# A change to a kernel

A Trainium2 kernel in raw Bass. Each change is traced through the code before it is run; then its result is given, and at the end why.

## The inputs

From the reference program:

~~~python
kernel_name = 'mk_sandwich_d1_jaxref_r4_3895c6'
_drawn_inputs = setup_inputs
def setup_inputs(seed: int=0):
    np.random.seed(seed)
    _w = jnp.asarray
    def _L0_attn_setup():
        import jax, jax.numpy as jnp
        import numpy as np
        import math
        B, S, D = (4, 512, 256)
        H = 16
        HD = D // H
        DL = 64
        LAMBDA_DECAY = 0.01
        key = jax.random.key(seed)
        ks = jax.random.split(key, 8)
        sc = lambda fan_in: 1.0 / math.sqrt(fan_in)
        return {'x': jax.random.normal(ks[0], (B, S, D), dtype=jnp.float32), 'W_q': jax.random.normal(ks[1], (D, D), dtype=jnp.float32) * sc(D), 'W_k': jax.random.normal(ks[2], (D, D), dtype=jnp.float32) * sc(D), 'W_v': jax.random.normal(ks[3], (D, D), dtype=jnp.float32) * sc(D), 'W_o': jax.random.normal(ks[4], (D, D), dtype=jnp.float32) * sc(D), 'W_down_kv': jax.random.normal(ks[5], (D, DL), dtype=jnp.float32) * sc(D), 'W_up_k': jax.random.normal(ks[6], (DL, D), dtype=jnp.float32) * sc(DL), 'W_up_v': jax.random.normal(ks[7], (DL, D), dtype=jnp.float32) * sc(DL)}
    _L0_attn_in = _L0_attn_setup()
    def _L0_ffn_setup():
        import jax, jax.numpy as jnp
        import numpy as np
        HIDDEN = 256
        N_ROUTED = 16
        N_SHARED = 2
        TOP_K = 2
        MID_R = HIDDEN // 4
        MID_S = HIDDEN // 2
        key = jax.random.key(seed)
        ks = jax.random.split(key, 8)
        s = 0.02
        return {'x': jax.random.normal(ks[0], (2, 256, HIDDEN), dtype=jnp.float32), 'router_w': jax.random.normal(ks[1], (HIDDEN, N_ROUTED), dtype=jnp.float32) * s, 'wg_r': jax.random.normal(ks[2], (N_ROUTED, HIDDEN, MID_R), dtype=jnp.float32) * s, 'wu_r': jax.random.normal(ks[3], (N_ROUTED, HIDDEN, MID_R), dtype=jnp.float32) * s, 'wd_r': jax.random.normal(ks[4], (N_ROUTED, MID_R, HIDDEN), dtype=jnp.float32) * s, 'wg_s': jax.random.normal(ks[5], (N_SHARED, HIDDEN, MID_S), dtype=jnp.float32) * s, 'wu_s': jax.random.normal(ks[6], (N_SHARED, HIDDEN, MID_S), dtype=jnp.float32) * s, 'wd_s': jax.random.normal(ks[7], (N_SHARED, MID_S, HIDDEN), dtype=jnp.float32) * s}
    _L0_ffn_in = _L0_ffn_setup()
    _d = {'L0_attn_x': _L0_attn_in['x'], 'L0_attn_W_q': _L0_attn_in['W_q'], 'L0_attn_W_k': _L0_attn_in['W_k'], 'L0_attn_W_v': _L0_attn_in['W_v'], 'L0_attn_W_o': _L0_attn_in['W_o'], 'L0_attn_W_down_kv': _L0_attn_in['W_down_kv'], 'L0_attn_W_up_k': _L0_attn_in['W_up_k'], 'L0_attn_W_up_v': _L0_attn_in['W_up_v'], 'L0_ffn_router_w': _L0_ffn_in['router_w'], 'L0_ffn_wg_r': _L0_ffn_in['wg_r'], 'L0_ffn_wu_r': _L0_ffn_in['wu_r'], 'L0_ffn_wd_r': _L0_ffn_in['wd_r'], 'L0_ffn_wg_s': _L0_ffn_in['wg_s'], 'L0_ffn_wu_s': _L0_ffn_in['wu_s'], 'L0_ffn_wd_s': _L0_ffn_in['wd_s']}
    _x0 = _d['L0_attn_x']
    _d['L0_attn_x'] = jax.random.normal(jax.random.fold_in(jax.random.key(seed), 1), (2, 2048, 256), dtype=_x0.dtype)
    del _x0
    return _d
def setup_inputs(seed=0):
    import zlib
    import numpy as np
    out = dict(_drawn_inputs(seed))
    spreads = {}
    factors = {}
    for name, (base, spread) in spreads.items():
        noise = np.random.default_rng([zlib.crc32(name.encode()), seed]).standard_normal(out[name].shape)
        drawn = base * np.exp(spread * noise) if base else spread * noise
        out[name] = jnp.asarray(drawn.astype(out[name].dtype))
    for name, factor in factors.items():
        out[name] = (out[name] * factor).astype(out[name].dtype)
    return out
~~~

## The kernel

This version passes the check below. Parts that the changes do not touch are left out, as marked.

~~~python
import numpy as np
import concourse.bass as bass
from concourse import mybir
from contextlib import ExitStack
F32 = mybir.dt.float32
U32 = mybir.dt.uint32
I32 = mybir.dt.int32
BF16 = mybir.dt.bfloat16
ALU = mybir.AluOpType
ACT = mybir.ActivationFunctionType
AX = mybir.AxisListType
P = 128
B, S, D = 2, 2048, 256
T = B * S
H, HD = 16, 16
LAT = 64
DECAY = 0.01
KD = D // P
STRIP = 32
KT = S // P
CH = 512
QC = S // CH
CT = CH // P
NB = T // CH
NE, MR = 16, 64
NSH, MS = 2, 128
HT = (NSH * MS + NE * MR) // P
EPT = P // MR
# ... lines 29 to 34 stand in the diff
    with ctx:
        sb = lambda n, s, d=F32: ctx.enter_context(nc.sbuf_tensor(n, s, d))
        sem = lambda n: ctx.enter_context(nc.semaphore(n))
        ident = sb("ident", [P, P])
        small = sb("small", [P, 1152])
        xT = sb("xT", [P, KD, T])
        V_all = sb("V_all", [P, B * H, KT, HD])
        decay = sb("decay", [P, 2, S])
        w_qk = sb("w_qk", [P, 2, KD, D])
        w_unit = sb("w_unit", [P, 2, KD, P])
        stack = sb("stack", [P, 2, 4, S], BF16)
        part = sb("part", [P, 2, 2, 3, CH], BF16)
        work = sb("work", [P, 13312])
        ps = ctx.enter_context(nc.psum_tensor("ps", [P, 8, CH], F32))
        dram = lambda n, s: nc.dram_tensor(n, s, F32, kind="Internal").ap()
        attn_dram = dram("attn_dram", [T, D])
        parts_dram = nc.dram_tensor("parts_dram", [4, 3, B * H, HD, S], BF16, kind="Internal").ap()
        common = dict(nc=nc, io=io, sb=sb, sem=sem, ident=ident, xT=xT, V_all=V_all, decay=decay, small=small,
                      w_qk=w_qk, w_unit=w_unit, stack=stack, part=part, work=work, ps=ps,
                      attn_dram=attn_dram, parts_dram=parts_dram)
        prologue(**common)
        attention(**common)
        router(**common)
        experts(**common)
def carve(t, at, *shape):
    n = int(np.prod(shape))
    v = t[:, at:at + n]
    names = "abcd"[:len(shape)]
# ... lines 63 to 69 stand in the diff
    w_kv = carve(work, 1536, KD, D)
    w_kvT = carve(work, 2048, KD, D)
    w_dn = carve(work, 2560, KD, LAT)
    w_uk = carve(work, 2688, D)
    w_uv = carve(work, 2944, D)
    w_cT = carve(work, 3200, D)
    w_veff = carve(work, 3456, KD, D)
    xin = carve(work, 4096, 4, CT, D)
    xn = carve(work, 8192, 2, CT, D)
    bn = carve(small, 0, NB, CT, 6)
    mv = carve(small, 192, NB, CT, 2)
# ... lines 81 to 92 stand in the diff
    with nc.Block() as block:
        @block.sync
        def _(sp):
            sp.dma_start(ident[:, :], io["c_ident"]).then_inc(ident_in, 16)
            for dst, name in ((w_k, "L0_attn_W_k"), (w_v, "L0_attn_W_v"), (w_dn, "L0_attn_W_down_kv"), (w_q, "L0_attn_W_q")):
# ... lines 98 to 129 stand in the diff
            for n in range(NB):
                dve.wait_ge(x_in[n % 4], 16 * (n // 4 + 1))
                for j in range(CT):
                    i = nc.vector.bn_stats(bn[:, n, j], xin[:, n % 4, j])
                i.then_inc(stats, 1)
                dve.wait_ge(stats, n + 1)
                for j in range(CT):
# ... lines 137 to 150 stand in the diff
            pe.wait_ge(kv_sum, 1)
            for k in range(KD):
                for i in range(KD):
                    m = nc.tensor.transpose(ps[:, 0, k * D + i * P:k * D + (i + 1) * P], w_kv[:, i, k * P:(k + 1) * P], ident[:, :])
            m.then_inc(kvT_ps, 1)
            pe.wait_ge(kvT_sb, 1)
            for k in range(KD):
                m = nc.tensor.matmul(ps[0:LAT, 1, 0:D], w_dn[:, k], w_kvT[:, k], start=k == 0, stop=k == KD - 1)
            m.then_inc(cT_ps, 1)
            pe.wait_ge(cT_sb, 1)
            for bank, up in ((2, w_uk), (3, w_uv)):
# ... lines 162 to 168 stand in the diff
                for k in range(KD):
# ... lines 170 to 194 stand in the diff
                for i in range(2):
                    act.wait_ge(v_ps, 2 * n + i + 1)
                    b, kt = divmod(n * CT + 2 * i, KT)
                    for j in range(2):
                        v = nc.scalar.copy(V_all[:, b * H:(b + 1) * H, kt + j], ps[:, 6 + i, j * D:(j + 1) * D].rearrange("p (h d) -> p h d", h=H))
                    v.then_inc(v_sb, 1)
def attention(nc, io, sb, sem, ident, xT, V_all, decay, small, w_qk, w_unit, stack, part, work, ps, attn_dram, parts_dram, **_):
    probs = carve(work, 0, 3, S)
    diag_s = carve(work, 6144, 2, S)
# ... lines 204 to 206 left out
    split = carve(work, 12288, 2, CH)
# ... lines 208 to 215 left out
    mrow3 = carve(small, 736, 3 * P // 2).bitcast(BF16).rearrange("p (i q) -> p i q", i=3)
    bound = carve(small, 928, 2)
    bound_new = carve(small, 930, 2)
    bound_all = carve(small, 932, 2)
    after_bd = carve(small, 934, 1)
    flags = carve(small, 936, B * H // 2 + 1).bitcast(I32)
    QL, QU, KL, KU = range(4)
    ACC = 6
    names = ("vg w proj_ps proj_free prep_link prep_sb sc_ps exp_done pv_done o_sb oT_ps rden_sb att_sb d_ps d_sb "
# ... lines 225 to 231 stand in the diff
    HALF = S // 2
    NHALF = 2 * NSTEP
    NPAIR = B * H // 2
    PPU = P // HD // 2
    ROWS = 6 * HD
    SCALE = 1.0 / D ** 0.5
    chunk = lambda c: slice(c * CH, (c + 1) * CH)
    def guarded(eng, slot, body, counts):
        eng.wait_ge(cst_in, 2 * 16)
# ... lines 241 to 267 left out
    def pairs(eng, pair):
        pair(0, True, True, False)
        with eng.Fori(1, NPAIR - PPU) as it:
            pair(it, True, False, False)
        with eng.Fori(NPAIR - PPU, NPAIR - 1) as it:
            pair(it, False, False, False)
        pair(NPAIR - 1, False, False, True)
    with nc.Block() as block:
        @block.sync
# ... lines 277 to 294 stand in the diff
                sp.dma_start(dst[bass.ds(it // (H // 2), 1), bass.ds(it % (H // 2), 1)].rearrange("b u p t d -> p (b u t) d"), att).then_inc(s_["att_out"], 16)
            def shift_rows(m, par):
                wait(sp, "mx_link", 4 * (m + 1))
                for q in (QL, QU):
# ... lines 299 to 311 stand in the diff
                    n = it * 2 + par
                    end = last and par
                    if not end:
# ... lines 315 to 327 stand in the diff
            store_att(NPAIR - 1)
            wait(sp, "att_out", 16 * NPAIR)
        @block.gpsimd
        def _(pool):
            prime(pool, "dg", "bd_all", "vg", "w", "att_out", "stk0", "stk1", "out0", "out1", "mx_rows")
            def values(m, par):
# ... lines 334 to 340 stand in the diff
            pool.wait_ge(vg_set, 2)
            values(0, 0)
            def bounds(slot):
                wait(pool, "bd", slot + 1)
                nc.gpsimd.tensor_tensor(after_bd, bound[:, 0:1], bound[:, 1:2], ALU.mult)
                nc.gpsimd.partition_all_reduce(bound_all, bound, P, bass.bass_isa.ReduceOp.max).then_inc(s_["bd_all"], 1)
            def place_diagonal(n, par, kt):
# ... lines 348 to 350 left out
                at = slice(kt * P, (kt + 1) * P)
                nc.gpsimd.tensor_tensor(probs[:, probs_of(par, kt), at], diag_s[:, par, at], ones, ALU.mult).then_inc(s_["dg"], 1)
            nc.gpsimd.memset(ones, 1.0).then_inc(vg_set, 1)
            pool.wait_ge(vg_set, 3)
            bounds(0)
            def pair(it, prep, first, last):
                for par in range(2):
                    n = it * 2 + par
# ... lines 359 to 365 stand in the diff
                            values(n + 1, 1 - par)
                        if kt == KT - 4 and par == 0:
                            bounds(it + 1)
            pairs(pool, pair)
        @block.vector
        def _(dve):
            prime(dve, *"proj_free prep_link prep_sb o_sb rden_sb att_sb d_sb mx_mul mx_red mx_all mx_neg mx_link mx_part z_add bd bd_link flag".split())
            def prepare(c, which, k, bank):
                at = slice(c * CH, (c + 1) * CH) if isinstance(c, int) else bass.ds(c * CH, CH)
                pt = part[:, which]
                wait(dve, "prep_sb", k)
                wait(dve, "proj_ps", k + 1)
                wait(dve, f"out{which}", k // 2 * 32)
                nc.vector.tensor_tensor(split[:, 0], ps[:, bank], decay[:, which, at], ALU.mult)
                nc.vector.tensor_tensor(split[:, 1], ps[:, bank], decay[:, 1 - which, at], ALU.mult)
                nc.vector.tensor_reduce(bound_new[:, which:which + 1], ps[:, bank], AX.X, ALU.max, apply_absolute_value=True).then_inc(s_["proj_free"], 1)
                wait(dve, "proj_free", k + 1)
                nc.vector.tensor_tensor(bound[:, which:which + 1], bound[:, which:which + 1], bound_new[:, which:which + 1], ALU.max)
                nc.vector.tensor_copy(pt[:, :, 0], split).then_inc(s_["prep_link"], 1)
                wait(dve, "prep_link", 3 * k + 1)
                nc.vector.tensor_tensor(split, split, pt[:, :, 0], ALU.subtract).then_inc(s_["prep_link"], 1)
                wait(dve, "prep_link", 3 * k + 2)
                nc.vector.tensor_copy(pt[:, :, 1], split).then_inc(s_["prep_link"], 1)
                wait(dve, "prep_link", 3 * k + 3)
                nc.vector.tensor_tensor(pt[:, :, 2], split, pt[:, :, 1], ALU.subtract).then_inc(s_["prep_sb"], 1)
            def set_flag(slot):
                wait(dve, "bd_all", slot + 1)
                nc.vector.tensor_tensor(bound_new[:, 0:1], bound_all[:, 0:1], bound_all[:, 1:2], ALU.mult).then_inc(s_["bd_link"], 1)
                wait(dve, "bd_link", slot + 1)
                at = flags[:, slot:slot + 1] if isinstance(slot, int) else flags[:, bass.ds(slot, 1)]
                nc.vector.tensor_scalar(at, bound_new[:, 0:1], SAFE, None, ALU.is_gt).then_inc(s_["flag"], 1)
            def normalise(m, par):
                wait(dve, "pv_done", (m + 1) * NSTEP)
                nc.vector.tensor_copy(O_sb, ps[:, ACC + par]).then_inc(s_["o_sb"], 1)
                wait(dve, "oT_ps", m + 1)
                oT = ps[:, ACC + par].rearrange("p (j c d) -> p j c d", j=CT, c=QC)
                nc.vector.reciprocal(rden, oT[:, :, :, HD]).then_inc(s_["rden_sb"], 1)
                wait(dve, "rden_sb", m + 1)
                if par == 0:
                    wait(dve, "att_out", m // 2 * 16)
                dst = att[:, :, par * HD:(par + 1) * HD].rearrange("p (c j) d -> p j c d", c=QC)
                nc.vector.tensor_tensor(dst, oT[:, :, :, 0:HD], rden.unsqueeze(3).to_broadcast([P, CT, QC, HD]),
                                        ALU.mult).then_inc(s_["att_sb"], 1)
            def diagonals(m, par, bank):
                if not isinstance(m, int) or m > 1:
                    wait(dve, "dg", (m - 1) * KT)
                for c in range(QC):
                    wait(dve, "d_ps", m * QC + c + 1)
                    nc.vector.tensor_tensor(diag_s[:, par, chunk(c)].rearrange("p (j m) -> p j m", m=P),
                                            ps[:, bank].rearrange("p (j m) -> p j m", m=P),
                                            dmask.unsqueeze(1).to_broadcast([P, CT, P]), ALU.mult).then_inc(s_["d_sb"], 1)
            def maxima(m, par, bank):
                for t in range(KT):
                    for kc in range(QC):
                        wait(dve, "mx_ps", m * (KT * QC) + t * QC + kc + 1)
                        if kc == t // CT:
                            blk = ps[:, bank, t % CT * P:(t % CT + 1) * P]
                            nc.vector.tensor_tensor(blk, blk, dmaskT, ALU.mult).then_inc(s_["mx_mul"], 1)
                            wait(dve, "mx_mul", m * KT + t + 1)
                        nc.vector.tensor_reduce(mpart[:, t, kc:kc + 1], ps[:, bank], AX.X, ALU.max).then_inc(s_["mx_red"], 1)
                wait(dve, "mx_red", (m + 1) * (KT * QC))
                nc.vector.tensor_reduce(mneg[:, 0:KT], mpart, AX.X, ALU.max).then_inc(s_["mx_all"], 1)
                wait(dve, "mx_all", m + 1)
                nc.vector.tensor_scalar(mneg[:, 0:KT], mneg[:, 0:KT], -1.0, None, ALU.mult).then_inc(s_["mx_neg"], 1)
# ... lines 430 to 436 left out
                wait(dve, "mx_link", 4 * m + 2)
                nc.vector.tensor_tensor(mleft[0:KT], mrow[0:KT], mrow3[0:KT, 0], ALU.subtract).then_inc(s_["mx_link"], 1)
                wait(dve, "mx_link", 4 * m + 3)
                nc.vector.tensor_copy(mrow3[0:KT, 1], mleft[0:KT]).then_inc(s_["mx_part"], 1)
                wait(dve, "mx_part", m + 1)
                nc.vector.tensor_tensor(mrow3[0:KT, 2], mleft[0:KT], mrow3[0:KT, 1], ALU.subtract).then_inc(s_["mx_link"], 1)
# ... lines 443 to 459 stand in the diff
            diagonals(0, 0, ACC + 1)
            guarded(dve, 0, lambda: maxima(0, 0, ACC + 1), counts)
            def pair(it, prep, first, last):
                for par in range(2):
                    n = it * 2 + par
                    idle = ACC + 1 - par
                    if not (first and par == 0):
# ... lines 467 to 475 stand in the diff
                    if not (last and par):
                        diagonals(n + 1, 1 - par, idle)
                        guarded(dve, it + par, lambda: maxima(n + 1, 1 - par, idle), counts)
            pairs(dve, pair)
            normalise(B * H - 1, 1)
        @block.tensor
        def _(pe):
            prime(pe, *"proj_ps sc_ps pv_done oT_ps d_ps mx_ps mxT_ps z_ps".split())
            def project(at, which, bank):
                for k in range(KD):
                    m = nc.tensor.matmul(ps[:, bank], w_unit[:, which, k], xT[:, k, at:at + CH] if isinstance(at, int) else xT[:, k, bass.ds(at, CH)],
                                         start=k == 0, stop=k == KD - 1)
                m.then_inc(s_["proj_ps"], 1)
# ... lines 489 to 502 left out
            def transposes(m, par):
                wait(pe, "o_sb", m + 1)
                for j in range(CT):
                    i = nc.tensor.transpose(ps[:, ACC + par, j * P:(j + 1) * P], O_sb[:, j * P:(j + 1) * P], ident[:, :])
                i.then_inc(s_["oT_ps"], 1)
# ... lines 508 to 513 left out
            def maxima(m, par, bank):
                for t in range(KT):
                    for kc in range(QC):
# ... lines 517 to 520 left out
                        for a, z, q, k in ((lo, mid, QL, KL), (mid, hi, QU, KU)):
                            if a < z:
                                i = nc.tensor.matmul(ps[:, bank, a - lo:z - lo], stack[0:ROWS, par, q, t * P:(t + 1) * P],
                                                     stack[0:ROWS, par, k, a:z], start=True, stop=True)
                        i.then_inc(s_["mx_ps"], 1)
                wait(pe, "mx_neg", m + 1)
                nc.tensor.transpose(ps[:, bank, 0:P], mneg, ident[:, :]).then_inc(s_["mxT_ps"], 1)
                wait(pe, "mx_link", 4 * m + 1)
                wait(pe, "mx_rows", (m + 1) * (6 * 16))
                for c in range(QC):
                    if c:
# ... lines 532 to 550 stand in the diff
                for par in range(2):
                    n = it * 2 + par
                    idle = ACC + 1 - par
                    end = last and par
                    wait(pe, "vg", n + 1)
                    for s in range(NSTEP):
                        scores(par, n, s, 0)
                        if s >= 2:
                            products(par, n, s - 2)
                        elif not (first and par == 0):
                            products(1 - par, n - 1, NSTEP - 2 + s)
                        scores(par, n, s, 1)
                        if s == 2 and not (first and par == 0):
                            transposes(n - 1, 1 - par)
# ... lines 565 to 585 stand in the diff
                    if not end:
                        wait(pe, "d_sb", (n + 2) * QC)
                        guarded(pe, it + par, lambda: maxima(n + 1, 1 - par, idle), counts)
            pairs(pe, pair)
            for s in (NSTEP - 2, NSTEP - 1):
                products(1, B * H - 1, s)
            transposes(B * H - 1, 1)
        @block.scalar
        def _(act):
            prime(act, "exp_done", "dexp")
            def pair(it, prep, first, last):
                for par in range(2):
# ... lines 598 to 600 left out
                    nc.scalar.activation(diag_s[:, par], diag_s[:, par], ACT.Exp, scale=SCALE).then_inc(s_["dexp"], 1)
                    for s in range(NSTEP):
                        for half in range(2):
# ... lines 604 to 606 left out
                            src = ps[:, half_of(s, half):half_of(s, half) + 2].rearrange("p a b -> p (a b)")
# ... lines 608 to 618 left out
def router(nc, io, sem, ident, xT, V_all, decay, small, w_qk, w_unit, stack, part, work, ps, attn_dram, **_):
# ... lines 620 to 626 left out
    xn = carve(work, 6144, CT, D)
# ... lines 628 to 636 left out
    mhalf, neg_mean, shift2 = carve(small, 80, CT), carve(small, 84, CT), carve(small, 88, CT)
# ... lines 638 to 648 left out
    s_ = {n: sem("r_" + n) for n in names}
    wait = lambda eng, name, v: eng.wait_ge(s_[name], v + PRIME)
    prime = lambda eng, *ns: [eng.sem_inc(s_[n], PRIME) for n in ns]
    a_in, xr_in, c_in = [sem(f"a_in{i}") for i in range(2)], [sem(f"xr_in{i}") for i in range(2)], sem("c_in")
    aT_ps, y_ps, dve_c, ve1, rs1, x1_sb, ve2, rs2, sh2, xn_sb = (sem(n) for n in (
        "aT_ps", "y_ps", "dve_c", "ve1", "rs1", "x1_sb", "ve2", "rs2", "sh2", "xn_sb"))
    top_c, lsub_sb, ex_sb, comb_sb, comb_ps, comb_out, pool_set = (sem(n) for n in (
        "top_c", "lsub_sb", "ex_sb", "comb_sb", "comb_ps", "comb_out", "pool_set"))
    ffn_in = sem("ffn_in")
# ... lines 658 to 673 left out
    with nc.Block() as block:
        @block.sync
        def _(sp):
            sp.dma_start(at_in[:, 0], a_dram[:, 0]).then_inc(a_in[0], 16)
            sp.dma_start(w_o, io["L0_attn_W_o"].rearrange("(k p) n -> p k n", p=P)).then_inc(c_in, 16)
            sp.dma_start(x_in[:, 0], x_dram[:, 0]).then_inc(xr_in[0], 16)
            sp.dma_start(at_in[:, 1], a_dram[:, 1]).then_inc(a_in[1], 16)
            sp.dma_start(w_r, io["L0_ffn_router_w"].rearrange("(k p) n -> p k n", p=P)).then_inc(c_in, 16)
            sp.dma_start(iota, io["c_iota"]).then_inc(c_in, 16)
            sp.dma_start(sel_f, io["c_sel"]).then_inc(c_in, 16)
            sp.dma_start(x_in[:, 1], x_dram[:, 1]).then_inc(xr_in[1], 16)
            rows = lambda w: w.rearrange("(k p) m -> p k m", p=P)
            def reload(n, par):
                sp.wait_ge(aT_ps, n + 1)
                sp.dma_start(at_in[:, par], a_dram[:, bass.ds(n + 2, 1)].rearrange("p o j d -> p (o j) d")).then_inc(a_in[par], 16)
                sp.wait_ge(x1_sb, n + 1)
                sp.dma_start(x_in[:, par], x_dram[:, bass.ds(n + 2, 1)].rearrange("p o j d -> p (o j) d")).then_inc(xr_in[par], 16)
            def expert_weights(i, first, count):
                r, s = ("L0_ffn_wg_r", "L0_ffn_wu_r")[i], ("L0_ffn_wg_s", "L0_ffn_wu_s")[i]
                for e in range(first, first + count):
                    if e < NSH:
                        dst, src = w_up[:, i, :, e], io[s][e]
                    else:
                        e -= NSH
                        dst, src = w_up[:, i, :, NSH + e // EPT, (e % EPT) * MR:(e % EPT + 1) * MR], io[r][e]
                    sp.dma_start(dst, rows(src)).then_inc(ffn_in, 16)
# ... lines 700 to 710 left out
            sp.dma_start(w_dn[:, 0:NSH], io["L0_ffn_wd_s"].rearrange("e m d -> m e d")).then_inc(ffn_in, 16)
            sp.dma_start(w_dn[:, NSH:], io["L0_ffn_wd_r"].rearrange("(h e) m d -> (e m) h d", e=EPT)).then_inc(ffn_in, 16)
            sp.wait_ge(ffn_in, 16 * (2 * NW + 2))
        @block.gpsimd
        def _(pool):
            nc.gpsimd.memset(mhalf, -0.5).then_inc(pool_set, 1)
            nc.gpsimd.tensor_copy(ident_b, ident[:, :]).then_inc(pool_set, 1)
            pool.wait_ge(pool_set, 2)
            def body(n, par, i):
                pool.wait_ge(ve1, n + 1)
                nc.gpsimd.tensor_tensor(rstd1, var1, mhalf, ALU.pow).then_inc(rs1, 1)
                pool.wait_ge(ve2, n + 1)
                nc.gpsimd.tensor_tensor(rstd2, var2, mhalf, ALU.pow).then_inc(rs2, 1)
                pool.wait_ge(rs2, n + 1)
                nc.gpsimd.tensor_tensor(shift2, neg_mean, rstd2, ALU.mult).then_inc(sh2, 1)
# ... lines 726 to 729 left out
        def _(dve):
# ... lines 731 to 770 left out
            done = [0]
            def step(ins):
                done[0] += 1
                ins.then_inc(top_c, 1)
                dve.wait_ge(top_c, done[0])
            bc = lambda v, w: v.unsqueeze(2).to_broadcast([P, NT, w])
            dve.wait_ge(c_in, 4 * 16)
            wait(dve, "lg_sb", NB)
            step(nc.vector.tensor_reduce(lmax, lg, AX.X, ALU.max))
            nc.vector.tensor_tensor(lg, lg, bc(lmax, NE), ALU.subtract).then_inc(lsub_sb, 1)
# ... lines 781 to 801 left out
            nc.vector.tensor_tensor(comb3[:, :, 2 * NE:], comb, comb3[:, :, NE:2 * NE], ALU.subtract).then_inc(comb_sb, 1)
            for n in range(0, NB, 2):
                dve.wait_ge(comb_ps, n + 1)
                nc.vector.tensor_copy(combT[:, n * CH:(n + 1) * CH], ps[0:3 * NE, n]).then_inc(comb_out, 1)
        @block.tensor
        def _(pe):
# ... lines 808 to 816 left out
            def project(n, par):
                wait(pe, "aT_sb", 2 * n + 2)
                wait(pe, "y_used", n - 1)
                for j in range(CT):
                    for k in range(KD):
                        m = nc.tensor.matmul(y_of(par, j), aT[:, k, j * P:(j + 1) * P], w_o[:, k], start=k == 0, stop=k == KD - 1)
                m.then_inc(y_ps, 1)
# ... lines 824 to 854 left out
            wait(pe, "lg_sb", NB)
# ... lines 856 to 860 left out
        def _(act):
# ... lines 862 to 874 left out
            def copy_normed(n):
                wait(act, "x2_ps", n + 1)
                wait(act, "lg_ps", n)
                for k in range(KD):
                    nc.scalar.copy(x2s[:, k], ps[:, 6 + k])
                    nc.scalar.copy(xT[:, k, rows_of(n)], ps[:, 6 + k]).then_inc(s_["x2_sb"], 1)
# ... lines 881 to 895 left out
            for n in range(1, NB, 2):
                act.wait_ge(comb_ps, n + 1)
                nc.scalar.copy(combT[:, n * CH:(n + 1) * CH], ps[0:3 * NE, n]).then_inc(comb_out, 1)
# ... lines 899 to 904 left out
def experts(nc, io, sem, xT, V_all, decay, small, w_unit, part, stack, work, ps, **_):
# ... lines 906 to 914 left out
    mv = carve(small, 32, CT, 2)
    ve = carve(small, 48, CT)
    rs = carve(small, 56, CT)
    mhalf = carve(small, 64, CT)
    g_ps, u_ps, c_ps, gate_sb, hu_sb, h_sb, dn_ps = (sem(n) for n in (
        "g_ps", "u_ps", "c_ps", "gate_sb", "hu_sb", "h_sb", "dn_ps"))
    fchain, fve, frs, fzn, fres, half3 = (sem(n) for n in ("fchain", "fve", "frs", "fzn", "fres", "half3"))
    out_done = [sem(f"out_done{i}") for i in range(2)]
# ... lines 923 to 928 left out
    with nc.Block() as block:
        @block.sync
        def _(sp):
            def body(n, par, i):
                sp.wait_ge(fres, n + 1)
                sp.dma_start(out_dram[:, bass.ds(n, 1)].rearrange("p o j d -> p (o j) d"), res[:, par]).then_inc(out_done[par], 16)
            loop(sp, body)
            for par in range(2):
                sp.wait_ge(out_done[par], 16 * NB // 2 + PRIME)
        @block.gpsimd
        def _(pool):
            for par in range(2):
                pool.sem_inc(out_done[par], PRIME)
            nc.gpsimd.memset(mhalf, -0.5).then_inc(half3, 1)
            pool.wait_ge(half3, 1)
            def body(n, par, i):
                pool.wait_ge(fve, n + 1)
                nc.gpsimd.tensor_tensor(rs, ve, mhalf, ALU.pow).then_inc(frs, 1)
            loop(pool, body)
        @block.scalar
        def _(act):
# ... lines 950 to 960 left out
        def _(pe):
            pe.sem_inc(dn_ps, PRIME)
            def body(n, par, i):
                for h in range(HT):
# ... lines 965 to 981 left out
                    if h >= NSH:
                        e = h - NSH
                        nc.tensor.matmul(ps[:, 4 + h % 2], sel[:, e], combT[:, bass.ds(n * CH, CH)], start=True, stop=True).then_inc(c_ps, 1)
# ... lines 985 to 994 left out
        def _(dve):
            for own in (hu_sb, h_sb, fzn):
                dve.sem_inc(own, PRIME)
            def body(n, par, i):
                dve.wait_ge(dn_ps, n + PRIME)
                for h in range(HT):
                    dve.wait_ge(u_ps, n * HT + h + 1)
                    dve.wait_ge(gate_sb, n * HT + h + 1 + PRIME)
                    nc.vector.tensor_tensor(hid[:, par, h], gate[:, h % 2], ps[:, 2 + h % 2], ALU.mult).then_inc(hu_sb, 1)
                    if h >= NSH:
                        dve.wait_ge(c_ps, n * NR + h - NSH + 1)
                        dve.wait_ge(hu_sb, n * HT + h + 1 + PRIME)
                        nc.vector.tensor_tensor(hid[:, par, h], hid[:, par, h], ps[:, 4 + h % 2], ALU.mult).then_inc(h_sb, 1)
# ... lines 1008 to 1018 left out
                nc.vector.tensor_tensor(ve, ve, mv[:, :, 1], ALU.add).then_inc(fve, 1)
# ... lines 1020 to 1030 left out
def constants():
    t = np.arange(S, dtype=np.float64) - S // 2
    decay = np.exp(np.array([-DECAY, DECAY])[:, None, None] * np.broadcast_to(t, (STRIP, S)))
# ... lines 1034 to 1038 left out
    out = {"c_ident": np.eye(P), "c_decay": decay, "c_diag": np.stack([diag, diag.T]), "c_sel": np.tile(sel, (3, 1, 1)),
           "c_iota": np.tile(np.arange(NE), (P, 1))}
    return {k: np.ascontiguousarray(v, dtype=np.float32) for k, v in out.items()}
def kernel(**inputs):
# ... lines 1043 to 1047 left out
    arrays, io = {}, {}
    for name, a in [(n, _np.ascontiguousarray(inputs[n])) for n in _INS] + list(constants().items()):
        arrays[f"in_{name}"] = a
        io[name] = nc.dram_tensor(f"in_{name}", a.shape, _mybir.dt.from_np(a.dtype), kind="ExternalInput").ap()
    io["out"] = nc.dram_tensor("out_0", (B, S, D), _mybir.dt.float32, kind="ExternalOutput").ap()
# ... lines 1053 to 1055 left out
~~~

## The check

Each version is built for the chip and then run in the instruction-level simulator with its race detector on. The run must end, and the outputs must be finite and agree with the reference within bounds. A version can fail by a data race, a semaphore race, a deadlock, NaN or inf, wrong values, a read of memory that it has not written, or a refusal by the build. The simulator fills memory that was never written with NaN and refuses most reads of bytes that still belong to an earlier tile.

## Change 1, to the kernel above

~~~diff
--- before.py
+++ after.py
@@ -29,6 +29,9 @@
 LN_EPS = 1e-5
 TOP_EPS = 1e-9
 SAFE = 60.0
+STACK_ROWS = 6 * HD
+STACK_DMAS = 24
+BF16_ONES = float(np.array([0x3F803F80], np.uint32).view(np.float32)[0])
 PRIME = 2
 def emit(nc, io):
     ctx = ExitStack()
@@ -63,7 +66,18 @@
     if len(shape) > 1:
         v = v.rearrange(f"p ({' '.join(names)}) -> p {' '.join(names)}", **{k: s for k, s in zip(names[1:], shape[1:])})
     return v
-def prologue(nc, io, sem, ident, xT, V_all, decay, small, w_qk, work, ps, **_):
+def chunk_at(c):
+    return slice(c * CH, (c + 1) * CH) if isinstance(c, int) else bass.ds(c * CH, CH)
+def store_parts(sp, parts_dram, part, rows, cols, which, done):
+    for a in range(2):
+        dst = parts_dram[2 * which + a].rearrange("i h d s -> i (h d) s")[:, rows, cols]
+        sp.dma_start(dst.rearrange("i r s -> r i s"), part[:, which, a]).then_inc(done, 16)
+def load_stack(sp, stack, parts_dram, m, par, done):
+    for kind in range(4):
+        for row, pt in enumerate((0, 0, 0, 1, 1, 2) if kind < 2 else (0, 1, 2, 0, 1, 0)):
+            src = parts_dram[kind, pt, bass.ds(m, 1)].rearrange("o d s -> (o d) s")
+            sp.dma_start(stack[row * HD:(row + 1) * HD, par, kind, :], src).then_inc(done, 16)
+def prologue(nc, io, sem, ident, xT, V_all, decay, small, w_qk, w_unit, stack, part, work, ps, parts_dram, **_):
     w_k = carve(work, 0, KD, D)
     w_v = carve(work, 512, KD, D)
     w_q = carve(work, 1024, KD, D)
@@ -81,12 +95,20 @@
     ve = carve(small, 256, NB, CT)
     rs = carve(small, 288, NB, CT)
     mhalf = carve(small, 320, CT)
+    neg_mean = carve(small, 324, NB, CT)
+    shift = carve(small, 356, NB, CT)
+    bound = carve(small, 928, 2)
+    bound_new = carve(small, 930, 2)
+    split = carve(work, 12288, 2, CH)
     ident_in, w_in, dec_in = sem("ident_in"), sem("w_in"), sem("dec_in")
     dec_ones = sem("dec_ones")
     x_in = [sem(f"x_in{i}") for i in range(4)]
     kv_sum, kvT_ps, kvT_sb = sem("kv_sum"), sem("kvT_ps"), sem("kvT_sb")
     cT_ps, cT_sb, eff_ps, eff_sb = sem("cT_ps"), sem("cT_sb"), sem("eff_ps"), sem("eff_sb")
     stats, aggr, var_eps, rstd, xn_ready = sem("stats"), sem("aggr"), sem("var_eps"), sem("rstd"), sem("xn_ready")
+    proj_ps, proj_free, prep_link, prep_sb, w_set, bound_set, rows_set, shift_c, stack_in = (sem("p_" + n) for n in (
+        "proj_ps", "proj_free", "prep_link", "prep_sb", "w_set", "bound_set", "rows_set", "shift_c", "stack_in"))
+    parts_out = [sem(f"p_out{i}") for i in range(2)]
     half_set, xT_ps, xT_sb, v_ps, v_sb = sem("half_set"), sem("xT_ps"), sem("xT_sb"), sem("v_ps"), sem("v_sb")
     x_dram = io["L0_attn_x"].rearrange("b s d -> (b s) d").rearrange("(n j p) d -> n p j d", j=CT, p=P)
     rows = lambda w: w.rearrange("(k p) n -> p k n", p=P)
@@ -98,32 +120,70 @@
                 sp.dma_start(dst, rows(io[name])).then_inc(w_in, 16)
             sp.dma_start(w_uk[0:LAT], io["L0_attn_W_up_k"]).then_inc(w_in, 16)
             sp.dma_start(w_uv[0:LAT], io["L0_attn_W_up_v"]).then_inc(w_in, 16)
-            for n in range(NB):
+            def load_block(n):
                 if n >= 4:
                     sp.wait_ge(xn_ready, n - 3)
                 sp.dma_start(xin[:, n % 4], x_dram[n]).then_inc(x_in[n % 4], 16)
+            for n in range(4):
+                load_block(n)
             for r in range(P // STRIP):
                 for sign in range(2):
                     sp.dma_start(decay[STRIP * r:STRIP * (r + 1), sign, :], io["c_decay"][sign]).then_inc(dec_in, 16)
+            for n in range(4, NB):
+                load_block(n)
+            for k in range(2 * QC):
+                sp.wait_ge(prep_sb, k + 1)
+                c, which = divmod(k, 2)
+                store_parts(sp, parts_dram, part, slice(0, P), chunk_at(c), which, parts_out[which])
+            for which in range(2):
+                sp.wait_ge(parts_out[which], 2 * 16 * QC)
+            load_stack(sp, stack, parts_dram, 0, 0, stack_in)
             sp.wait_ge(w_in, 6 * 16)
-            sp.wait_ge(dec_in, 8 * 16)
+            sp.wait_ge(stack_in, 16 * STACK_DMAS)
         @block.gpsimd
         def _(pool):
             nc.gpsimd.memset(mhalf, -0.5).then_inc(half_set, 1)
             pool.wait_ge(half_set, 1)
             for n in range(NB):
                 pool.wait_ge(var_eps, n + 1)
-                nc.gpsimd.tensor_tensor(rs[:, n], ve[:, n], mhalf, ALU.pow).then_inc(rstd, 1)
+                nc.gpsimd.tensor_tensor(rs[:, n], ve[:, n], mhalf, ALU.pow).then_inc(shift_c, 1)
+                pool.wait_ge(shift_c, n + 1)
+                nc.gpsimd.tensor_tensor(shift[:, n], neg_mean[:, n], rs[:, n], ALU.mult).then_inc(rstd, 1)
+                if n == 1:
+                    pool.wait_ge(eff_sb, 1)
+                    nc.gpsimd.tensor_copy(w_unit[:, :, :, :], w_qk[:, :, :, 0:P]).then_inc(w_set, 1)
+                if n >= NB - 4:
+                    if n == NB - 4:
+                        pool.wait_ge(w_set, 1)
+                    par, kind, value = ((0, 0, 0.0), (0, 2, BF16_ONES), (1, 0, 0.0), (1, 2, BF16_ONES))[n - (NB - 4)]
+                    rows = stack[STACK_ROWS:P, par, kind:kind + 2, :].rearrange("p a s -> p (a s)").bitcast(F32)
+                    nc.gpsimd.memset(rows, value).then_inc(rows_set, 1)
+                    pool.wait_ge(rows_set, n - (NB - 4) + 1)
         @block.vector
         def _(dve):
-            def normalise(n):
-                dve.wait_ge(rstd, n + 1)
-                if n >= 2:
-                    dve.wait_ge(xT_ps, 2 * (n - 1))
-                for j in range(CT):
-                    i = nc.vector.tensor_scalar(xn[:, n % 2, j], xin[:, n % 4, j], mv[:, n, j, 0:1],
-                                                rs[:, n, j:j + 1], ALU.subtract, ALU.mult)
-                i.then_inc(xn_ready, 1)
+            def prepare(k):
+                c, which = divmod(k, 2)
+                pt = part[:, which]
+                src = ps[:, k % 4]
+                dve.wait_ge(proj_ps, k + 1)
+                if k >= 1:
+                    dve.wait_ge(prep_sb, k)
+                if k >= 2:
+                    dve.wait_ge(parts_out[which], 2 * 16 * (k // 2))
+                nc.vector.tensor_tensor(split[:, 0], src, decay[:, which, chunk_at(c)], ALU.mult)
+                nc.vector.tensor_tensor(split[:, 1], src, decay[:, 1 - which, chunk_at(c)], ALU.mult)
+                nc.vector.tensor_reduce(bound_new[:, which:which + 1], src, AX.X, ALU.max, apply_absolute_value=True).then_inc(proj_free, 1)
+                dve.wait_ge(proj_free, k + 1)
+                nc.vector.tensor_tensor(bound[:, which:which + 1], bound[:, which:which + 1], bound_new[:, which:which + 1], ALU.max)
+                nc.vector.tensor_copy(pt[:, :, 0], split).then_inc(prep_link, 1)
+                dve.wait_ge(prep_link, 3 * k + 1)
+                nc.vector.tensor_tensor(split, split, pt[:, :, 0], ALU.subtract).then_inc(prep_link, 1)
+                dve.wait_ge(prep_link, 3 * k + 2)
+                nc.vector.tensor_copy(pt[:, :, 1], split).then_inc(prep_link, 1)
+                dve.wait_ge(prep_link, 3 * k + 3)
+                nc.vector.tensor_tensor(pt[:, :, 2], split, pt[:, :, 1], ALU.subtract).then_inc(prep_sb, 1)
+            nc.vector.memset(bound, 0.0).then_inc(bound_set, 1)
+            dve.wait_ge(bound_set, 1)
             dve.wait_ge(w_in, 6 * 16)
             nc.vector.tensor_tensor(w_kv, w_k, w_v, ALU.add).then_inc(kv_sum, 1)
             nc.vector.tensor_copy(w_qk[:, 0], w_q)
@@ -137,14 +197,18 @@
                     i = nc.vector.bn_aggr(mv[:, n, j], bn[:, n, j])
                 i.then_inc(aggr, 1)
                 dve.wait_ge(aggr, n + 1)
+                nc.vector.tensor_scalar(neg_mean[:, n], mv[:, n, :, 0], -1.0, None, ALU.mult)
                 nc.vector.tensor_scalar(ve[:, n], mv[:, n, :, 1], LN_EPS, None, ALU.add).then_inc(var_eps, 1)
                 if n == 1:
                     dve.wait_ge(eff_ps, 1)
                     nc.vector.tensor_copy(w_qk[:, 1], ps[:, 2, :].rearrange("p (k n) -> p k n", k=KD))
                     nc.vector.tensor_copy(w_veff, ps[:, 3, :].rearrange("p (k n) -> p k n", k=KD)).then_inc(eff_sb, 1)
-                if n >= 1:
-                    normalise(n - 1)
-            normalise(NB - 1)
+                if n >= 3:
+                    if n == 3:
+                        dve.wait_ge(dec_in, 8 * 16)
+                    for k in range(2 * (n - 3), 2 * (n - 2)):
+                        if k < 2 * QC:
+                            prepare(k)
         @block.tensor
         def _(pe):
             pe.wait_ge(ident_in, 16)
@@ -162,7 +226,7 @@
                 for k in range(KD):
                     m = nc.tensor.matmul(ps[:, bank, k * D:(k + 1) * D], w_cT[0:LAT, k * P:(k + 1) * P], up[0:LAT], start=True, stop=True)
             m.then_inc(eff_ps, 1)
-            for n in range(NB):
+            def transposes(n):
                 pe.wait_ge(xn_ready, n + 1)
                 if n >= 1:
                     pe.wait_ge(xT_sb, 2 * n)
@@ -170,25 +234,49 @@
                     for j in range(CT):
                         m = nc.tensor.transpose(ps[:, 4 + k, j * P:(j + 1) * P], xn[:, n % 2, j, k * P:(k + 1) * P], ident[:, :])
                     m.then_inc(xT_ps, 1)
+            transposes(0)
+            for n in range(NB):
                 if n == 0:
                     pe.wait_ge(eff_sb, 1)
                 pe.wait_ge(xT_sb, 2 * n + 2)
                 for j in range(CT):
                     if j % 2 == 0 and n >= 1:
                         pe.wait_ge(v_sb, 2 * (n - 1) + j // 2 + 1)
+                    if j == 2 and n < NB - 1:
+                        transposes(n + 1)
                     for k in range(KD):
                         at = (n * CT + j) * P
                         m = nc.tensor.matmul(ps[:, 6 + j // 2, (j % 2) * D:(j % 2 + 1) * D], xT[:, k, at:at + P],
                                              w_veff[:, k], start=k == 0, stop=k == KD - 1)
                     if j % 2:
                         m.then_inc(v_ps, 1)
+                if n < QC:
+                    for which in range(2):
+                        i = 2 * n + which
+                        if i == 0:
+                            pe.wait_ge(w_set, 1)
+                        if i >= 4:
+                            pe.wait_ge(proj_free, i - 3)
+                        for k in range(KD):
+                            m = nc.tensor.matmul(ps[:, i % 4], w_unit[:, which, k], xT[:, k, n * CH:(n + 1) * CH], start=k == 0, stop=k == KD - 1)
+                        m.then_inc(proj_ps, 1)
         @block.scalar
         def _(act):
             act.wait_ge(kvT_ps, 1)
             nc.scalar.copy(w_kvT, ps[:, 0, :].rearrange("p (k n) -> p k n", k=KD)).then_inc(kvT_sb, 1)
             act.wait_ge(cT_ps, 1)
             nc.scalar.copy(w_cT[0:LAT], ps[0:LAT, 1, 0:D]).then_inc(cT_sb, 1)
+            def normalise(n):
+                act.wait_ge(rstd, n + 1)
+                if n >= 2:
+                    act.wait_ge(xT_ps, 2 * (n - 1))
+                for j in range(CT):
+                    i = nc.scalar.activation(xn[:, n % 2, j], xin[:, n % 4, j], ACT.Identity, bias=shift[:, n, j:j + 1], scale=rs[:, n, j:j + 1])
+                i.then_inc(xn_ready, 1)
+            normalise(0)
             for n in range(NB):
+                if n < NB - 1:
+                    normalise(n + 1)
                 for k in range(KD):
                     act.wait_ge(xT_ps, 2 * n + k + 1)
                     nc.scalar.copy(xT[:, k, n * CH:(n + 1) * CH], ps[:, 4 + k, :]).then_inc(xT_sb, 1)
@@ -225,7 +313,7 @@
              "mx_ps mx_mul mx_red mx_all mx_neg mxT_ps mx_link mx_part mx_rows z_ps z_add bd bd_link bd_all flag dg dexp").split()
     s_ = {n: sem("a_" + n) for n in names}
     s_.update(att_out=sem("a_att_out"), stk0=sem("a_stk0"), stk1=sem("a_stk1"), out0=sem("a_out0"), out1=sem("a_out1"))
-    cst_in, vg_set, stack_set, mneg_set = sem("cst_in"), sem("vg_set"), sem("stack_set"), sem("mneg_set")
+    cst_in, vg_set, mneg_set = sem("cst_in"), sem("vg_set"), sem("mneg_set")
     wait = lambda eng, name, v: eng.wait_ge(s_[name], v + PRIME)
     prime = lambda eng, *ns: [eng.sem_inc(s_[n], PRIME) for n in ns]
     NSTEP = KT
@@ -277,18 +365,6 @@
         def _(sp):
             sp.dma_start(dmask, io["c_diag"][0]).then_inc(cst_in, 16)
             sp.dma_start(dmaskT, io["c_diag"][1]).then_inc(cst_in, 16)
-            def load_stack(m, par):
-                for kind in range(4):
-                    for row, pt in enumerate((0, 0, 0, 1, 1, 2) if kind in (QL, QU) else (0, 1, 2, 0, 1, 0)):
-                        src = parts_dram[kind, pt, bass.ds(m, 1)].rearrange("o d s -> (o d) s")
-                        sp.dma_start(stack[row * HD:(row + 1) * HD, par, kind, :], src).then_inc(s_[f"stk{par}"], 16)
-            def store_parts(unit, c, which, k):
-                wait(sp, "prep_sb", k + 1)
-                for a in range(2):
-                    kind = 2 * which + a
-                    dst = parts_dram[kind].rearrange("i h d s -> i (h d) s")
-                    dst = dst[:, bass.ds(unit * P, P), bass.ds(c * CH, CH)].rearrange("i r s -> r i s")
-                    sp.dma_start(dst, part[:, which, a]).then_inc(s_[f"out{which}"], 16)
             def store_att(it):
                 wait(sp, "att_sb", 2 * it + 2)
                 dst = attn_dram.rearrange("(b t p) (u d) -> b u p t d", b=B, p=P, d=2 * HD)
@@ -299,13 +375,6 @@
                     for i in range(3):
                         dst = stack[ROWS + i:ROWS + i + 1, par, q, :].rearrange("a (t p) -> a t p", p=P)
                         sp.dma_start(dst, mrow3[0:KT, i, :]).then_inc(s_["mx_rows"], 16)
-            for c in range(QC):
-                for which in range(2):
-                    store_parts(0, c, which, 2 * c + which)
-            for which in range(2):
-                wait(sp, f"out{which}", 32 * QC)
-            sp.wait_ge(stack_set, 4)
-            load_stack(0, 0)
             guarded(sp, 0, lambda: shift_rows(0, 0), {"mx_rows": 6 * 16})
             def pair(it, prep, first, last):
                 for par in range(2):
@@ -315,13 +384,14 @@
                         wait(sp, "sc_ps", n * NHALF)
                         if not first:
                             for which in range(2):
-                                wait(sp, f"out{which}", ((it + par) // PPU + 1) * (32 * QC))
-                        load_stack(n + 1, 1 - par)
+                                wait(sp, f"out{which}", (it + par) // PPU * (32 * QC))
+                        load_stack(sp, stack, parts_dram, n + 1, 1 - par, s_[f"stk{1 - par}"])
                     if par == 0 and not first:
                         store_att(it - 1)
                     if par == 0 and prep:
                         for which in range(2):
-                            store_parts(it // PPU + 1, it % PPU, which, 2 * QC + 2 * it + which)
+                            wait(sp, "prep_sb", 2 * it + which + 1)
+                            store_parts(sp, parts_dram, part, bass.ds((it // PPU + 1) * P, P), chunk_at(it % PPU), which, s_[f"out{which}"])
                     if not end:
                         guarded(sp, it + par, lambda: shift_rows(n + 1, 1 - par), {"mx_rows": 6 * 16})
             pairs(sp, pair)
@@ -334,7 +404,6 @@
                 nc.gpsimd.tensor_copy(Vg[:, par, :, 0:HD], V_all[:, bass.ds(m, 1)].rearrange("p o k d -> p (o k) d")).then_inc(s_["vg"], 1)
             def weights(half):
                 nc.gpsimd.tensor_copy(w_unit[:, :, :, :], w_qk[:, :, :, bass.ds(half * P, P)]).then_inc(s_["w"], 1)
-            weights(0)
             nc.gpsimd.memset(Vg, 0.0).then_inc(vg_set, 1)
             pool.wait_ge(vg_set, 1)
             nc.gpsimd.memset(Vg.rearrange("p a k c -> p (a k) c")[:, :, HD:HD + 1], 1.0).then_inc(vg_set, 1)
@@ -359,7 +428,7 @@
                     for kt in range(KT):
                         place_diagonal(n, par, kt)
                         if kt == 0 and par == 0 and prep:
-                            wait(pool, "proj_ps", 2 * QC + 2 * it)
+                            wait(pool, "proj_ps", 2 * it)
                             weights((it // PPU + 1) % KD)
                         if kt == 3 and not (last and par):
                             wait(pool, "pv_done", n * NSTEP)
@@ -443,17 +512,9 @@
                 for c in range(QC):
                     wait(dve, "z_ps", m * QC + c + 1)
                     nc.vector.tensor_tensor(diag_s[:, par, chunk(c)], diag_s[:, par, chunk(c)], ps[:, bank], ALU.add).then_inc(s_["z_add"], 1)
-            for par in range(2):
-                nc.vector.memset(stack[ROWS:P, par, QL:QU + 1, :], 0.0).then_inc(stack_set, 1)
-                nc.vector.memset(stack[ROWS:P, par, KL:KU + 1, :], 1.0).then_inc(stack_set, 1)
-            nc.vector.memset(bound, 0.0)
             nc.vector.memset(mneg, 0.0).then_inc(mneg_set, 1)
             dve.wait_ge(mneg_set, 1)
             dve.wait_ge(cst_in, 2 * 16)
-            for c in range(QC):
-                for which in range(2):
-                    prepare(c, which, 2 * c + which, ACC + 1)
-            wait(dve, "prep_sb", 2 * QC)
             dve.sem_inc(s_["bd"], 1)
             counts = {"mx_mul": KT, "mx_red": KT * QC, "mx_all": 1, "mx_neg": 1, "mx_link": 4, "mx_part": 1, "z_add": QC}
             set_flag(0)
@@ -467,9 +528,9 @@
                         normalise(n - 1, 1 - par)
                     if par == 0 and prep:
                         for which in range(2):
-                            prepare(it % PPU, which, 2 * QC + 2 * it + which, idle)
+                            prepare(it % PPU, which, 2 * it + which, idle)
                     if par == 0:
-                        wait(dve, "prep_sb", 2 * QC + 2 * it + 2 if prep else 2 * QC + 2 * (NPAIR - PPU))
+                        wait(dve, "prep_sb", 2 * it + 2 if prep else 2 * (NPAIR - PPU))
                         dve.sem_inc(s_["bd"], 1)
                     else:
                         set_flag(it + 1)
@@ -532,19 +593,11 @@
                         wait(pe, "z_add", m * QC + c)
                     nc.tensor.matmul(ps[:, bank], stack[ROWS:ROWS + 3, par, KL, 0:P], stack[ROWS:ROWS + 3, par, QL, chunk(c)],
                                      start=True, stop=True).then_inc(s_["z_ps"], 1)
-            wait(pe, "w", 1)
-            for k in range(2 * QC):
-                if k:
-                    wait(pe, "proj_free", k)
-                project(k // 2 * CH, k % 2, ACC + 1)
-            wait(pe, "proj_free", 2 * QC)
-            wait(pe, "stk0", 24 * 16)
             for c in range(QC):
                 if c:
                     wait(pe, "d_sb", c)
                 diagonal(0, 0, c, ACC + 1)
             wait(pe, "d_sb", QC)
-            pe.wait_ge(stack_set, 4)
             counts = {"mx_ps": KT * QC, "mxT_ps": 1, "z_ps": QC}
             guarded(pe, 0, lambda: maxima(0, 0, ACC + 1), counts)
             def pair(it, prep, first, last):
@@ -565,21 +618,21 @@
                         if par == 0 and prep:
                             at = ((it // PPU + 1) // KD) * S + (it % PPU) * CH
                             if s == 5:
-                                wait(pe, "w", it + 2)
+                                wait(pe, "w", it + 1)
                                 if not first:
                                     wait(pe, "att_sb", n)
                                 project(at, 0, idle)
                             if s == 8:
-                                wait(pe, "proj_free", 2 * QC + 2 * it + 1)
+                                wait(pe, "proj_free", 2 * it + 1)
                                 project(at, 1, idle)
                         if s >= NSTEP - QC - 1 and s < NSTEP - 1 and not end:
                             c = s - (NSTEP - QC - 1)
                             if c:
                                 wait(pe, "d_sb", (n + 1) * QC + c)
                             else:
-                                wait(pe, "stk" + str(1 - par), (it + 1 + par) * 384)
+                                wait(pe, "stk" + str(1 - par), (it + 1) * (16 * STACK_DMAS))
                                 if par == 0 and prep:
-                                    wait(pe, "proj_free", 2 * QC + 2 * it + 2)
+                                    wait(pe, "proj_free", 2 * it + 2)
                                 elif not (first and par == 0):
                                     wait(pe, "att_sb", n)
                             diagonal(n + 1, 1 - par, c, idle)
~~~

### Trace

1. The hunks in order.
- Constants: `STACK_ROWS` = 96, `STACK_DMAS` = 24, `BF16_ONES`.
- `store_parts` and `load_stack` move to module level, and `chunk_at` is added.
- New prologue carves: `neg_mean` small[324:356], `shift` [356:388], `bound` [928:930], `bound_new` [930:932], `split` work[12288:13312]. New semaphores `p_*`.
- SP: the decay loads move between x blocks 3 and 4. Eight part stores and the load of `stack` par 0 are added, and the `dec_in` wait goes.
- Pool: `shift`, the `w_unit` copy, four memsets of `stack[96:128]`.
- DVE: `normalise` leaves; `prepare(k)` arrives, reading banks k % 4.
- PE: `transposes(n + 1)` is issued at j == 2; projections go into banks 0 to 3.
- ACT: `normalise` becomes an Identity activation.
- Attention: the start-up work is removed and the counts drop by 2·QC = 8 or by one unit.

2. Space and names. `mhalf` ends at 324, so `neg_mean` and `shift` (32 words each) follow without overlap. `xn` ends at 8192 + 2048 = 10240, below `split`. `bound` has the same offset in both functions, so the value carries over. The pool line `rows = stack[...]` assigns a name local to the pool function; SP's `rows` lambda is untouched.

3. Are the new operands legal? The memset view of `stack[96:128, par, kind:kind+2, :]` is 4096 contiguous bf16, read as 2048 float32 from partition 96. The pattern 0x3F803F80 is two bf16 ones, on kinds 2 and 3 (KL, KU). Zeros go on kinds 0 and 1, as in the removed block. Pool touches SBUF only. The activation takes `[P,1]` fp32 pointers for bias and scale and computes x·rs − mean·rs, the old value up to rounding.

4. Does `shift` read a finished `neg_mean`? `neg_mean` carries no increment; the next DVE instruction increments `var_eps`, which Pool awaits at n + 1. The Trainium skill ("PSUM — Partial Sum Buffer") gives the Vector queue as strict FIFO, and ("VectorE: DVE Perf Modes") says the next op starts after the pipe empties, while warning that this is no visibility fence for a read by the next op on the same engine. The reader here is Pool, behind the later instruction's semaphore and also behind `shift_c`. `rstd` is raised by the `shift` write, after `shift_c` n + 1, so ACT sees both `rs` and `shift`.

5. Is there a cycle early in the prologue? DVE at n = 1 raises `var_eps` 2, then waits for `eff_ps`, which needs only ACT's first two copies. Pool raises `rstd` 2 before its `eff_sb` wait. ACT's `normalise(1)` needs `rstd` 2. `normalise(2)` needs `rstd` 3 and `xT_ps` 2, which `transposes(0)` gives. No link points backward.

6. Is there a cycle around `prepare`? DVE at n = 3 raises `var_eps` 4, then runs prepare(0) and prepare(1), which need `proj_ps` 1 and 2 from PE trip 0. That trip includes `transposes(1)` (`xn_ready` 2, `xT_sb` 2) and `w_set`, all available.
- At n = 4, prepare(2) waits for `parts_out[0]` ≥ 32, so SP must already be in its store loop.
- SP gets there only after `load_block(7)`, which waits for `xn_ready` ≥ 4, that is `normalise(3)`.
- `normalise(3)` needs `rstd` 4 (from `var_eps` 4, given) and `xT_ps` ≥ 4 (`transposes(1)`). ACT issues it at trip 2, after trip 1's copies, which need `v_ps` 3 and 4.
- In PE trip 1, j = 2 calls `transposes(2)`, needing `xn_ready` 3 and `xT_sb` 4. Both come before ACT's v copies of trip 1.
- So `xn_ready` 4 arrives with nothing from DVE beyond n = 3, and SP stores k = 0 and 1.

7. The later trips. PE i = 4 (trip 2) waits for `proj_free` 1, and i = 7 (trip 3) for `proj_free` 4, from prepare(3) at DVE n = 4. DVE n = 4 needs x block 4 (`xn_ready` 1) and `proj_ps` 4 (trip 1). PE trip 3 calls `transposes(4)`, needing `rstd` 5, which is raised from `var_eps` 5 before prepare(2). DVE n = 6 needs `proj_ps` 8 from trip 3, whose inputs stop at `xn_ready` 5. At n = 7, k = 8 and 9 are skipped. The chain ends.

8. PSUM banks. Bank 0 was read by ACT before `kvT_sb`, bank 1 before `cT_sb`, and banks 2 and 3 by DVE before `eff_sb`; PE has waited on all three. Reuse at i ≥ 4 waits for `proj_free` i − 3, raised by the last of the three readers of bank i % 4. `transposes(n+1)` overwrites banks 4 and 5 after `xT_sb` ≥ 2n + 2, the copies of block n. The projection reads `xT` block n behind the same wait.

9. `xn` and `xin`. `normalise(n)` overwrites slot n % 2 after `xT_ps` ≥ 2(n − 1), both transposes of block n − 2. ACT's read of `xin` follows the DMA through `x_in`, `stats`, `var_eps` and `rstd`. SP reloads after `xn_ready` n − 3, which follows the `bn_stats` reads by the same chain.

10. The part stores. `parts_out[which]` gains 32 per store pair. prepare(k) waits for 32·(k // 2), the full count issued so far, and the next store on that semaphore waits for `prep_sb` k + 1, after that wait. The final wait of 128 precedes `load_stack`. `split` is reused after `prep_sb` k. `bound` is updated before the instruction that ends in `prep_sb`, and `bound_new[which]` is rewritten only after a later `prep_sb` wait. `decay` is read behind `dec_in` 128, which replaces the removed SP wait.

11. Pool's neighbours. The memsets write rows 96 to 127 and `load_stack` writes rows 0 to 95, which are disjoint. Each memset is awaited through `rows_set`, `w_set` is awaited at n = 4, and `stack_in` 384 at SP's end. The removed `stack_set`, `stk0` and `w` waits therefore rest on the Block boundary. The Trainium skill does not say what that boundary does. The printed attention code reads `V_all` and `xT` from the prologue with no prologue semaphore, so these new results cross by that same route, with their producers awaited before the exit.

12. Attention counts.
- `weights` runs once per prep pair, so `w` at it + 1 fits. Its guard `proj_ps` 2·it covers all earlier projections.
- Attention's `prepare` with k = 2·it + which waits for `out` k // 2 · 32 = 32·it, the stores of earlier pairs.
- SP at it = 3, par = 1 loads head 8 (unit 1) after 128, the four stores of it = 0 to 3. At it = 11, par = 1 it waits for 384, the total of 12 prep pairs. At it = 15, par = 0 it waits for 384 again.
- `prep_sb` ends at 24.

13. The stack counts. `stk1` is loaded at par 0 of each pair, (it + 1) loads, so (it + 1)·384. `stk0` is loaded at par 1; with the first load now on `stack_in`, it also stands at (it + 1)·384, where the old count was it + 2. Other `stk` waits may stand in lines 489 to 502 and 508 to 513, which are left out.

14. The first use of bank ACC + 1. The `diagonal(0, 0, c, 7)` write follows the prologue's `v` copies across the boundary. `dve.sem_inc(s_["bd"], 1)` now follows only the `mneg_set` and `cst_in` waits, and `bound` was finished in the prologue. In pair 0, PE's first `project` into `idle` = 7 comes after `d_sb` QC and the guarded maxima, as before; `part` is free because SP awaited 128 on both stores.

15. Weighing. No traced count disagrees, no cycle closes, and each new PSUM and SBUF reuse has its wait. The riskiest new access is prepare(2) overwriting `part` while SP might still be held at `load_block(7)`. `dve.wait_ge(parts_out[which], 2 * 16 * (k // 2))` orders it, and `xn_ready` 4 is reachable without it. Some risk remains in step 4's uncounted write, the Block boundary and the lines left out. The forecast is a pass.

Verdict before the run: it passes the check (chance of passing: 72 in 100).

### Result

The version failed with a data race.

~~~text
RaceCondition: Serialization hazard (Pool instruction with Q7 core 6 writing SBUF partitions 96-111 then Pool instruction with Q7 core 0 writing SBUF partitions 96-111): the earlier instruction is Pool instruction #17 and engine Pool is only synchronized with Pool instructions through #16 when the current instruction issues; two Q7 cores both reading, or both writing, the same 16 SBUF partitions at the same time can corrupt data and hang the Pool engine (seen on trn2 hardware). Make the Pool engine wait for the earlier instruction's completion before it issues the current one.
Earlier instruction:
I-156 :  PL TensorTensor wait:S[p_shift_c]>=5 out=[dt.float32@small_set+372:[[1152, 128], [1, 4]]] in=[dt.float32@small_set+340:[[1152, 128], [1, 4]], dt.float32@small_set+304:[[1152, 128], [1, 4]]] op=AluOpType.mult  update:S[rstd]++1
Current instruction:
I-158 :  PL Memset wait:S[p_w_set]>=1 out=[dt.float32@stack_set+786432:[[8192, 32], [1, 2048]]] mode=Const constant=0  update:S[p_rows_set]++1
~~~

## Trying a fix

The message pairs Pool instruction #17, the `shift` multiply for n = 4 (output at small+372 = 356 + 16), with the memset of `stack[96:128]`. Pool counts its cores from the operand's start partition: the multiply starts at 0, so core 6 writes partitions 96-111; the memset starts at 96, so core 0 writes them. Pool's `shift_c` ≥ 5 wait covers Pool's instructions only through the `pow`, #16, and `w_set` only those through the older copy. Change 1's `if n >= NB - 4:` block therefore issues the memset with the multiply possibly running, and likewise at n = 5, 6 and 7. `rows_set` guards only what follows each memset. A repair must make Pool wait for the multiply itself. Its own `rstd` count n + 1 marks that completion; waiting inside the block covers all four memsets.

~~~diff
--- before.py
+++ after.py
@@ -154,4 +154,5 @@
                     nc.gpsimd.tensor_copy(w_unit[:, :, :, :], w_qk[:, :, :, 0:P]).then_inc(w_set, 1)
                 if n >= NB - 4:
+                    pool.wait_ge(rstd, n + 1)
                     if n == NB - 4:
                         pool.wait_ge(w_set, 1)
~~~

`rstd` rises once per block, from the `shift` multiply, so n + 1 means that the multiply just issued has completed. The multiply needs nothing that comes after this wait, so no cycle forms; `rows_set` still separates each memset from the next `pow`. No space or other count changes. The remaining risk is a second fault hidden behind this early stop, most likely in the attention counts or in a wait on a left-out line, though the printed counts agree. Chance of passing: 85 in 100.

The patched version passed the check.

The pass confirms that the overlap was the fault that stopped the run, and no further fault showed in the check; the patched version was not run on a chip. The patch cures it: each memset of `stack` rows now follows that trip's finished `shift` write. It gives up only the overlap of those two instructions. A wait on the multiply is not the only repair, as the try's "must" suggests: with the memsets back on `nc.vector`, no Pool pair of this kind would remain in the prologue. That version was not run.

## Why change 1 failed

The deciding rule: two Q7 cores must not both read, or both write, the same 16 partitions at once, even in different tensors. It comes from the message; the Trainium skill ("GPSIMD Engine Reference") adds that consecutive Pool instructions are no barrier between cores. Before the change, Pool's prologue had no such pair; these rows were set on `nc.vector`.

The message reports corruption and hangs seen on trn2. This kernel on a chip: not run.

The trace in hindsight. Step 11, "Pool's neighbours", went wrong: "Each memset is awaited through `rows_set`, `w_set` is awaited at n = 4". These facts are true, but they cover what follows each memset and the copy from n = 1. The instruction directly before it, the `shift` write, appears in step 4 for its operands and its reader, and was not set against the memset. Step 11 compared the memset's rows only with those of `load_stack`.

The printed loop showed the gap: in the failing version `rstd` is incremented on Pool and not awaited there, and the memsets are the prologue's only Pool instructions that start at `STACK_ROWS` = 96 and not at partition 0. Step 3 noted "from partition 96" and asked about legality and values, not about order. Step 15 carried the omission on: it wrongly ranked the `part` reuse as riskiest and forecast a pass. The counts of steps 6, 10 and 12 hold on recount.

To carry over. When a change adds a Pool instruction whose operand starts at a different partition from its Pool neighbours, check for a completion wait on the earlier Pool instructions that may still be running as well as on the new one. Do so even when the two touch different tensors, if different cores would both read, or both write, the same 16 partitions.
